# Splitting the first patch-tile load and the embedding-weight load into halves, with the first embed waiting half by half, and a shorter PE warm-up

A Trainium2 kernel in raw Bass, reviewed for correctness before it was run.

## The reference

~~~python
import numpy as np
import jax
import jax.numpy as jnp
def _softmax(x, axis=-1):
    return jax.nn.softmax(x, axis=axis)
def _gelu(x):
    return jax.nn.gelu(x, approximate=True)
def _silu(x):
    return jax.nn.silu(x)
def _sigmoid(x):
    return jax.nn.sigmoid(x)
def _layernorm(x, axis=-1, eps=1e-05):
    m = jnp.mean(x, axis=axis, keepdims=True)
    v = jnp.var(x, axis=axis, keepdims=True)
    return (x - m) / jnp.sqrt(v + eps)
def _scatter_add(tgt, idx, src, axis=0):
    return tgt.at[idx].add(src)
def _segment_sum(src, seg, n):
    return jax.ops.segment_sum(src, seg, n)
kernel_name = 'mk_vit_tower_d1_tok_img768_r4_b7b4ca'
def setup_inputs(seed: int=0):
    np.random.seed(seed)
    _w = jnp.asarray
    def _rec_inputs():
        import jax
        import jax.numpy as jnp
        _rk = jax.random.key(seed)
        x = 7.57192e-06 + 1.00007 * jax.random.normal(jax.random.fold_in(_rk, 1), (16, 3, 96, 96), jnp.float32)
        return x
    x = _rec_inputs()
    def _L0_tok_setup():
        import jax, jax.numpy as jnp
        import numpy as np
        PH, PW = (16, 16)
        key = jax.random.key(seed)
        k1, k2, k3 = jax.random.split(key, 3)
        B, C, H, Wd = (64, 3, 224, 224)
        embed_dim = 192
        input_dim = C * PH * PW
        images = jax.random.normal(k1, (B, C, H, Wd), dtype=jnp.float32)
        W = jax.random.normal(k2, (embed_dim, input_dim), dtype=jnp.float32) * 0.02
        b = jax.random.normal(k3, (embed_dim,), dtype=jnp.float32) * 0.02
        return {'images': images, 'W': W, 'b': b}
    _L0_tok_all = _L0_tok_setup()
    _L0_tok_in = {k: v for k, v in _L0_tok_all.items() if k in ('W', 'b')}
    del _L0_tok_all
    def _L0_attn_setup():
        import jax, jax.numpy as jnp
        import numpy as np
        def depthwise_conv1d(x, w, pad):
            return jax.lax.conv_general_dilated(x, w, window_strides=(1,), padding=[(pad, pad)], dimension_numbers=('NCH', 'OIH', 'NCH'), feature_group_count=x.shape[1])
        key = jax.random.key(seed)
        ks = jax.random.split(key, 6)
        B, L, D, F = (2, 512, 192, 64)
        return {'x': jax.random.normal(ks[0], (B, L, D), jnp.float32), 'w_in': jax.random.normal(ks[1], (D, 4 * D), jnp.float32) * D ** (-0.5), 'b_in': jnp.zeros((4 * D,), jnp.float32), 'w_filt': jax.random.normal(ks[2], (F, D), jnp.float32) * F ** (-0.5), 'b_filt': jnp.zeros((D,), jnp.float32), 'w_short': jax.random.normal(ks[3], (D, 1, 3), jnp.float32) * 0.5, 'b_short': jnp.zeros((D,), jnp.float32), 'w_out': jax.random.normal(ks[4], (D, D), jnp.float32) * D ** (-0.5), 'b_out': jnp.zeros((D,), jnp.float32)}
    _L0_attn_all = _L0_attn_setup()
    _L0_attn_in = {k: v for k, v in _L0_attn_all.items() if k in ('w_in', 'b_in', 'w_filt', 'b_filt', 'w_short', 'b_short', 'w_out', 'b_out')}
    del _L0_attn_all
    def _L0_ffn_setup():
        import jax, jax.numpy as jnp
        import numpy as np
        EMB = 192
        HID = 288
        NUM_EXPERTS = 8
        TOP_K = 2
        key = jax.random.key(seed)
        ks = jax.random.split(key, 8)
        s = 0.02
        x = jax.random.normal(ks[0], (4, 256, EMB), dtype=jnp.float32)
        router_w = jax.random.normal(ks[1], (EMB, NUM_EXPERTS), dtype=jnp.float32) * s
        router_b = jnp.zeros((NUM_EXPERTS,), dtype=jnp.float32)
        w1 = jax.random.normal(ks[2], (NUM_EXPERTS, EMB, HID), dtype=jnp.float32) * s
        b1 = jnp.zeros((NUM_EXPERTS, HID), dtype=jnp.float32)
        w2 = jax.random.normal(ks[3], (NUM_EXPERTS, HID, EMB), dtype=jnp.float32) * s
        b2 = jnp.zeros((NUM_EXPERTS, EMB), dtype=jnp.float32)
        return {'x': x, 'router_w': router_w, 'router_b': router_b, 'w1': w1, 'b1': b1, 'w2': w2, 'b2': b2}
    _L0_ffn_all = _L0_ffn_setup()
    _L0_ffn_in = {k: v for k, v in _L0_ffn_all.items() if k in ('router_w', 'router_b', 'w1', 'b1', 'w2', 'b2')}
    del _L0_ffn_all
    return {'x': x, 'L0_tok_W': _L0_tok_in['W'], 'L0_tok_b': _L0_tok_in['b'], 'L0_attn_w_in': _L0_attn_in['w_in'], 'L0_attn_b_in': _L0_attn_in['b_in'], 'L0_attn_w_filt': _L0_attn_in['w_filt'], 'L0_attn_b_filt': _L0_attn_in['b_filt'], 'L0_attn_w_short': _L0_attn_in['w_short'], 'L0_attn_b_short': _L0_attn_in['b_short'], 'L0_attn_w_out': _L0_attn_in['w_out'], 'L0_attn_b_out': _L0_attn_in['b_out'], 'L0_ffn_router_w': _L0_ffn_in['router_w'], 'L0_ffn_router_b': _L0_ffn_in['router_b'], 'L0_ffn_w1': _L0_ffn_in['w1'], 'L0_ffn_b1': _L0_ffn_in['b1'], 'L0_ffn_w2': _L0_ffn_in['w2'], 'L0_ffn_b2': _L0_ffn_in['b2']}
def reference(x, L0_tok_W, L0_tok_b, L0_attn_w_in, L0_attn_b_in, L0_attn_w_filt, L0_attn_b_filt, L0_attn_w_short, L0_attn_b_short, L0_attn_w_out, L0_attn_b_out, L0_ffn_router_w, L0_ffn_router_b, L0_ffn_w1, L0_ffn_b1, L0_ffn_w2, L0_ffn_b2):
    import jax
    import jax.numpy as jnp
    def _L0_tok_ref(images, W, b):
        import jax, jax.numpy as jnp
        import numpy as np
        PH, PW = (16, 16)
        B, C, H, Wd = images.shape
        Hn, Wn = (H // PH, Wd // PW)
        x = images.reshape(B, C, Hn, PH, Wn, PW)
        x = x.transpose(0, 2, 4, 1, 3, 5)
        x = x.reshape(B, Hn * Wn, C * PH * PW)
        return jnp.einsum('bnd,ed->bne', x, W) + b
    def _L0_attn_ref(x, w_in, b_in, w_filt, b_filt, w_short, b_short, w_out, b_out):
        import jax, jax.numpy as jnp
        import numpy as np
        def depthwise_conv1d(x, w, pad):
            return jax.lax.conv_general_dilated(x, w, window_strides=(1,), padding=[(pad, pad)], dimension_numbers=('NCH', 'OIH', 'NCH'), feature_group_count=x.shape[1])
        B, L, D = x.shape
        F = w_filt.shape[0]
        x_short = depthwise_conv1d(x.transpose(0, 2, 1), w_short, 1).transpose(0, 2, 1) + b_short
        proj = x @ w_in + b_in
        x_proj, z_proj, v1, v2 = jnp.split(proj, 4, axis=-1)
        z = jax.nn.silu(z_proj)
        t = jnp.arange(L, dtype=jnp.float32)[:, None]
        f = jnp.arange(F, dtype=jnp.float32)[None, :]
        pos_basis = jnp.sin(t * f / F)
        filt = (pos_basis @ w_filt + b_filt).T
        conv = depthwise_conv1d(x_proj.transpose(0, 2, 1), filt[:, None, :], L // 2)[:, :, :L]
        y = conv.transpose(0, 2, 1) * v1 * v2 * z
        return (y + x_short) @ w_out + b_out
    def _L0_ffn_ref(x, router_w, router_b, w1, b1, w2, b2):
        import jax, jax.numpy as jnp
        import numpy as np
        EMB = 192
        HID = 288
        NUM_EXPERTS = 8
        TOP_K = 2
        B, N, E = x.shape
        T = B * N
        logits = jnp.einsum('bne,ef->bnf', x, router_w) + router_b
        probs = jax.nn.softmax(logits, axis=-1)
        topk_probs, topk_idx = jax.lax.top_k(probs, TOP_K)
        flat_x = x.reshape(T, E)
        flat_idx = topk_idx.reshape(T, TOP_K)
        flat_w = topk_probs.reshape(T, TOP_K)
        gates = jnp.zeros((T, NUM_EXPERTS), dtype=x.dtype)
        gates = gates.at[jnp.arange(T)[:, None], flat_idx].add(flat_w)
        out = jnp.zeros((T, E), dtype=x.dtype)
        for e in range(NUM_EXPERTS):
            h = jax.nn.gelu(flat_x @ w1[e] + b1[e], approximate=False)
            y = h @ w2[e] + b2[e]
            out = out + y * gates[:, e:e + 1]
        return out.reshape(B, N, E)
    h = _L0_tok_ref(x, L0_tok_W, L0_tok_b)
    h = h + _L0_attn_ref(_layernorm(h, axis=-1), L0_attn_w_in, L0_attn_b_in, L0_attn_w_filt, L0_attn_b_filt, L0_attn_w_short, L0_attn_b_short, L0_attn_w_out, L0_attn_b_out)
    h = h + _L0_ffn_ref(_layernorm(h, axis=-1), L0_ffn_router_w, L0_ffn_router_b, L0_ffn_w1, L0_ffn_b1, L0_ffn_w2, L0_ffn_b2)
    return h
_drawn_inputs = setup_inputs
def setup_inputs(seed=0):
    import zlib
    import numpy as np
    out = dict(_drawn_inputs(seed))
    spreads = {'L0_attn_b_in': (0.0, 0.1),
     'L0_attn_b_filt': (0.0, 0.1),
     'L0_attn_b_short': (0.0, 0.306),
     'L0_attn_b_out': (0.0, 0.3),
     'L0_ffn_router_b': (0.0, 0.8),
     'L0_ffn_b1': (0.0, 0.8),
     'L0_ffn_b2': (0.0, 0.8)}
    factors = {'L0_ffn_router_w': 8.0, 'L0_ffn_w1': 8.0, 'L0_ffn_w2': 8.0}
    for name, (base, spread) in spreads.items():
        noise = np.random.default_rng([zlib.crc32(name.encode()), seed]).standard_normal(out[name].shape)
        drawn = base * np.exp(spread * noise) if base else spread * noise
        out[name] = jnp.asarray(drawn.astype(out[name].dtype))
    for name, factor in factors.items():
        out[name] = (out[name] * factor).astype(out[name].dtype)
    return out
~~~

## The kernel before

This version passed the check below.

Parts that the change does not touch are left out, as marked.

~~~python
import math
import concourse.bass as bass
from concourse import mybir
from contextlib import ExitStack
D = 192
DA, DB = 128, 64
IMAGES, SEQ = 16, 36
TOK = IMAGES * SEQ
TT = [(s, min(128, TOK - s)) for s in range(0, TOK, 128)]
NT = len(TT)
PIX = 768
KP = PIX // 128
PAIRS = IMAGES // 2
PTOK = 2 * SEQ
POINTS = 54
PF = 2 * POINTS
HALF = TOK // 2
HIM = IMAGES // 2
TAPS = 64
E = 8
HID = 288
HC = E * HID // 128
GATE_COL = [(192, 128), (320, 128), (448, 128), (576, 128), (704, 64)]
P_BZA, P_BZB, P_BV1A, P_BV2A, P_BV2B, P_WSA, P_WSB, P_BSA, P_BSB, P_B1 = 0, 1, 2, 3, 4, 5, 8, 11, 12, 13
NPAR = P_B1 + HC
CHUNKS = [(0, 1), (2, 3, 4)]
EPS = 1e-5
W2_STEPS = {0: 1, 1: 2, 3: 3, 5: 4, 9: 5}
LN2_STEPS = {1: 2, 2: 3, 3: 4}
ROUTE_STEP = 9
PIECES = 6
W1P = HC * 128 // PIECES
W2P = HC // PIECES
WARM = 11
GE_RING, RING = 5, 6
FOLD = [(HC - 4, HC - 3), (HC - 8, HC - 7, HC - 6)]
TR2_BANK = (4, 2, 4, 5, 4)
MERGE_BANK = (2, 3, 2, 3, 4)
G_LAG, DOWN_LAG = 2, 5
ROWS128 = dict(ident=128, tokb=D, par=NPAR, iota=E, rb=E, rw=2 * E)
ROWS65 = dict(waug=D, basis=2 * PF)
ROWS108 = dict(fwd=PF, inv=2 * PTOK)
LATE128 = dict(wo_a=D, wo_b=D, bout=D)
def columns(pack):
    at, found = 0, {}
    for name, width in pack.items():
        found[name] = slice(at, at + width)
        at += width
    return found
def build(nc, xt, tokw, win, binx, rows128, rows65, rows108, late128, b2, w1, w2, c_sel, out):
    f32, f32r, u32 = mybir.dt.float32, mybir.dt.float32r, mybir.dt.uint32
    ALU, ACT, AX = mybir.AluOpType, mybir.ActivationFunctionType, mybir.AxisListType
    ctx = ExitStack()
    with ctx:
        def sb(name, shape, dt=f32):
            return ctx.enter_context(nc.sbuf_tensor(name, shape, dt))
        def sem(name):
            return ctx.enter_context(nc.semaphore(name))
        x_s = sb("x_s", [128, KP * TOK])
        tokw_s = sb("tokw_s", [128, KP, D])
        win_s = sb("win_s", [128, 2, 4 * D])
        win_h = sb("win_h", [128, 2, 4 * D], f32r)
        win_l = sb("win_l", [128, 2, 4 * D], f32r)
        pk128 = sb("pk128", [128, sum(ROWS128.values())])
        pk65 = sb("pk65", [TAPS + 1, sum(ROWS65.values())])
        pk108 = sb("pk108", [PF, sum(ROWS108.values())])
        pkl = sb("pkl", [128, sum(LATE128.values())])
        at = columns(ROWS128)
        ident_s, tokb_s, par_s, iota_s, rb_s = (pk128[:, at[n]] for n in ("ident", "tokb", "par", "iota", "rb"))
        rw_s = pk128[:, at["rw"]].rearrange("p (a e) -> p a e", a=2)
        at = columns(ROWS65)
        waug_s = pk65[:, at["waug"]]
        basis_s = pk65[:, at["basis"]].rearrange("p (a r) -> p a r", a=2)
        at = columns(ROWS108)
        fwd_s = pk108[:PTOK + 1, at["fwd"]]
        inv_s = pk108[:, at["inv"]].rearrange("p (a t) -> p a t", a=2)
        at = columns(LATE128)
        woa_s, wob_s, bout_s = pkl[:, at["wo_a"]], pkl[:DB, at["wo_b"]], pkl[:, at["bout"]]
        rw_hl = sb("rw_hl", [128, 2, 2, E], f32r)
        stage = sb("stage", [128, PIECES, 2 * W1P])
        w1_h = sb("w1_h", [128, 2, HC * 128], f32r)
        w1_l = sb("w1_l", [128, 2, HC * 128], f32r)
        w2_hl = sb("w2_hl", [128, HC, 2, D], f32r)
        b2_s = sb("b2_s", [2 * E, D])
        b2_hl = sb("b2_hl", [2 * E, 2, D], f32r)
# ... lines 86 to 104 left out
        xp_s = win_s[:PTOK + 1, :, :].rearrange("p a n -> p (a n)").rearrange("p (g d) -> p g d", d=D)
        p_s = [x_s[:PF, n * PAIRS * D:(n + 1) * PAIRS * D].rearrange("p (g d) -> p g d", d=D) for n in range(2)]
        zs_a = sb("zs_a", [DA, 2, HALF])
        zs_b = sb("zs_b", [128, 2, HALF])
# ... lines 109 to 114 left out
        yt_b = y_b = sb("y_b", [DB, TOK])
        tokw_flat = tokw_s[:, :, :].rearrange("p a d -> p (a d)")
        outer = [[tokw_flat[:(DA, DB)[k], (2 * k + tap) * HALF:(2 * k + tap + 1) * HALF] for tap in range(2)] for k in range(2)]
        lg = sb("lg", [128, NT, E])
# ... lines 119 to 129 left out
        gt = sb("gt", [128, NT, E])
        ghl = sb("ghl", [128, NT, 2 * E])
        gT = sb("gT", [2 * E, TOK], f32r)
        CW = max(sum(TT[t][1] for t in ts) for ts in CHUNKS)
        ge, gm = (x_s[:, n * GE_RING * CW:(n + 1) * GE_RING * CW].rearrange("p (r c) -> p r c", c=CW) for n in range(2))
        gmh = sb("gmh", [128, RING, CW], f32r)
        gml = sb("gml", [128, RING, CW], f32r)
        bank = [ctx.enter_context(nc.psum_tensor(f"bank{i}", [128, 512], f32)) for i in range(8)]
        ld_tokw, ld_win, ld_128, ld_65, ld_108, ld_late, ld_b2, ld_binx, ld_sel, stored = map(
            sem, ["ld_tokw", "ld_win", "ld_128", "ld_65", "ld_108", "ld_late", "ld_b2", "ld_binx", "ld_sel", "stored"])
        ld_w1, ld_w2 = ([sem(f"ld_{n}_{q}") for q in range(PIECES)] for n in ("w1", "w2"))
        ld_x = [sem(f"ld_x{t}") for t in range(NT)]
        tok_done, spec_mm, tr_done, px_done, fwd_done, gate_mm, wo_done = map(
            sem, ["tok_done", "spec_mm", "tr_done", "px_done", "fwd_done", "gate_mm", "wo_done"])
        tr2_done, rt_done, gtr_done, up_done, gb_done, down_done, acc_done = map(
            sem, ["tr2_done", "rt_done", "gtr_done", "up_done", "gb_done", "down_done", "acc_done"])
        win_hi, w1_hi, w2_hi, sm_hi, win_lo, w1_lo, w2_lo, sm_lo = map(
            sem, ["win_hi", "w1_hi", "w2_hi", "sm_hi", "win_lo", "w1_lo", "w2_lo", "sm_lo"])
        idle_set, powers_set = sem("idle_set"), sem("powers_set")
        eps_set, lg_set, spec_ev, h_ready, hb_ready, h2_ready = map(
            sem, ["eps_set", "lg_set", "spec_ev", "h_ready", "hb_ready", "h2_ready"])
        xt_ready = sem("xt_ready")
        eps_added = [sem(f"eps_added{k}") for k in (1, 2)]
        stat, var_ready, sd_ready, rs_ready, xn_ready, hi_ready, split = (
            [sem(f"{n}{k}") for k in (1, 2)] for n in
            ("stat", "var_ready", "sd_ready", "rs_ready", "xn_ready", "hi_ready", "split"))
        px_ev, spec_mul, silu_done, gate_done, xs_mid, xs_step, yt_done = map(
            sem, ["px_ev", "spec_mul", "silu_done", "gate_done", "xs_mid", "xs_step", "yt_done"])
        inv_done, y_done = ([sem(f"{n}_{k}") for k in "ab"] for n in ("inv_done", "y_done"))
        lg_ev = [sem("lg_ev_0"), sem("lg_ev_1")]
        folded = sem("folded")
        mx_ready, dl_ready, ix_ready, best, exp_done, sum_ready, ghl_ready, gT_ready = map(
            sem, ["mx_ready", "dl_ready", "ix_ready", "best", "exp_done", "sum_ready", "ghl_ready", "gT_ready"])
        gelu_done, gm_done, gmh_done, gml_done, fin_done = map(
            sem, ["gelu_done", "gm_done", "gmh_done", "gml_done", "fin_done"])
        steps = [(c, j) for c in range(len(CHUNKS)) for j in range(HC)]
        NS = len(steps)
        def chunk_cols(c):
            s = TT[CHUNKS[c][0]][0]
            return s, sum(TT[t][1] for t in CHUNKS[c])
        def piece1(q):
            return stage[:, q, :].rearrange("p (a n) -> p a n", a=2)
        def piece2(q):
            return stage[:, q, :W2P * D].rearrange("p (j d) -> p j d", d=D)
        def transposed(b, rows):
            return bank[b][:, :256].rearrange("p (a c) -> p a c", a=2)[:, :, :rows]
        def tile_of(token):
            return token // 128
        block = ctx.enter_context(nc.Block())
        @block.sync
        def _(sp):
            def load_x(t):
                s, n = TT[t]
                sp.dma_start(x_s[:, KP * s:KP * (s + n)], xt[:, KP * s:KP * (s + n)]).then_inc(ld_x[t], 16)
            load_x(0)
            load_x(1)
            load_x(2)
            sp.dma_start(win_s[:, :, :], win).then_inc(ld_win, 16)
            load_x(3)
            load_x(4)
            for q in range(PIECES):
                sp.dma_start(stage[:, q, :], w1[:, q, :]).then_inc(ld_w1[q], 16)
            sp.wait_ge(win_lo, 2)
            sp.dma_start(xp_s[PTOK:PTOK + 1, :, :], binx.partition_broadcast(PAIRS).rearrange("(o g) d -> o g d", o=1)).then_inc(ld_binx, 16)
            for q in range(PIECES):
                sp.wait_ge(w1_lo, q + 1)
                sp.dma_start(stage[:, q, :W2P * D], w2[:, q, :]).then_inc(ld_w2[q], 16)
            for t, (s, n) in enumerate(TT):
                sp.wait_ge(fin_done, t + 1)
                sp.dma_start(out[s:s + n, :], o_s[:n, t, :]).then_inc(stored, 16)
            sp.wait_ge(stored, 16 * NT)
        @block.gpsimd
        def _(pool):
            g = nc.gpsimd
            g.memset(eps_s[:, :], EPS).then_inc(eps_set, 1)
            g.memset(lg[:, :, :], 0.0).then_inc(lg_set, 1)
            g.memset(minus_half[:, :], -0.5)
            g.memset(euler[:, :], math.e).then_inc(powers_set, 1)
            pool.dma_start(sel_r[:, :], c_sel).then_inc(ld_sel, 16)
            def low_w1(q):
                pool.wait_ge(w1_hi, q + 1)
                c = slice(q * W1P, (q + 1) * W1P)
                g.tensor_tensor(w1_l[:, :, c], piece1(q), w1_h[:, :, c].bitcast(f32), ALU.subtract).then_inc(w1_lo, 1)
            def low_w2(q):
                pool.wait_ge(w2_hi, q + 1)
                c = slice(q * W2P, (q + 1) * W2P)
                g.tensor_tensor(w2_hl[:, c, 1, :], piece2(q), w2_hl[:, c, 0, :].bitcast(f32), ALU.subtract).then_inc(w2_lo, 1)
            def with_bias(t):
                rows = TT[t][1]
                pool.wait_ge(h_ready, t + 1)
                g.tensor_tensor(hb_s[:rows, t, :], h_s[:rows, t, :], bout_s[:rows, :], ALU.add).then_inc(hb_ready, 1)
            for k in range(2):
                pool.wait_ge(win_hi, k + 1)
                g.tensor_tensor(win_l[:, k, :], win_s[:, k, :], win_h[:, k, :].bitcast(f32), ALU.subtract).then_inc(win_lo, 1)
            pool.wait_ge(sm_hi, 2)
            g.tensor_tensor(rw_hl[:, :, 1, :], rw_s, rw_hl[:, :, 0, :].bitcast(f32), ALU.subtract).then_inc(sm_lo, 1)
            g.tensor_tensor(b2_hl[:, 1, :], b2_s[:, :], b2_hl[:, 0, :].bitcast(f32), ALU.subtract).then_inc(sm_lo, 1)
            low_w1(0)
            def inverse_deviation(n, t):
                rows = TT[t][1]
                pool.wait_ge(var_ready[n], t + 1)
                g.tensor_scalar(mv[n][:rows, t, 1:2], mv[n][:rows, t, 1:2], EPS, None, ALU.add).then_inc(eps_added[n], 1)
                pool.wait_ge(eps_added[n], 1 if n == 0 else t + 1)
                g.tensor_tensor(rs[n][:rows, t:t + 1], mv[n][:rows, t, 1:2], minus_half[:rows, :], ALU.pow).then_inc(rs_ready[n], 1)
            def exponentials(c):
                ts = CHUNKS[c]
                w = slice(ts[0], ts[-1] + 1)
                pool.wait_ge(dl_ready, c + 1)
                g.tensor_tensor(ex[:, w, :], euler[:, :len(ts) * E].rearrange("p (t e) -> p t e", e=E), dl[:, w, :], ALU.pow).then_inc(exp_done, 1)
            def short(h):
                im = slice(h * HIM, (h + 1) * HIM)
                for tap in range(2):
                    for k, xs in enumerate((xs_a, xs_b)):
                        sv = xs[:, :].rearrange("p (b l) -> p b l", l=SEQ)[:, im, :]
                        ov = outer[k][tap].rearrange("p (b l) -> p b l", l=SEQ)
                        if tap == 0:
                            pool.wait_ge(xs_mid, 2 * h + k + 1)
                            dst, src = sv[:, :, 1:], ov[:, :, :-1]
                        else:
                            pool.wait_ge(xs_step, 4 * h + k + 1)
                            dst, src = sv[:, :, :-1], ov[:, :, 1:]
                        g.tensor_tensor(dst, dst, src, ALU.add).then_inc(xs_step, 1)
            pool.wait_ge(powers_set, 1)
            inverse_deviation(0, NT - 1)
            low_w1(1)
            pool.wait_ge(ld_late, 16)
            with_bias(0)
            with_bias(1)
            short(0)
            low_w1(2)
            low_w1(3)
            with_bias(2)
            with_bias(3)
            inverse_deviation(1, 0)
            inverse_deviation(1, 1)
            short(1)
            with_bias(4)
            low_w1(4)
            low_w1(5)
            low_w2(0)
            low_w2(1)
            low_w2(2)
            inverse_deviation(1, 2)
            inverse_deviation(1, 3)
            low_w2(3)
            inverse_deviation(1, 4)
            low_w2(4)
            low_w2(5)
            exponentials(1)
        @block.scalar
        def _(act):
            act.dma_start(tokw_s[:, :, :], tokw).then_inc(ld_tokw, 16)
            act.dma_start(pk128[:, :], rows128).then_inc(ld_128, 16)
            act.dma_start(pk65[:, :], rows65).then_inc(ld_65, 16)
            act.dma_start(pk108[:, :], rows108).then_inc(ld_108, 16)
            act.dma_start(b2_s[:, :], b2).then_inc(ld_b2, 16)
            act.dma_start(pkl[:, :], late128).then_inc(ld_late, 16)
            def cut_high(dst, src, done):
                nc.scalar.activation(dst, src, ACT.Copy).then_inc(done, 1)
            def deviation(t):
                rows = TT[t][1]
                act.wait_ge(var_ready[0], t + 1)
                nc.scalar.activation(sd[0][:rows, t:t + 1], mv[0][:rows, t, 1:2], ACT.Sqrt,
                                     bias=eps_s[:rows, :]).then_inc(sd_ready[0], 1)
            def high_w1(q):
                act.wait_ge(ld_w1[q], 16)
                cut_high(w1_h[:, :, q * W1P:(q + 1) * W1P], piece1(q), w1_hi)
            def high_w2(q):
                act.wait_ge(ld_w2[q], 16)
                cut_high(w2_hl[:, q * W2P:(q + 1) * W2P, 0, :], piece2(q), w2_hi)
            def cut_tile(n, t, done, b):
                s, rows = TT[t]
                act.wait_ge(done, t + 1)
                nc.scalar.activation(xth[:, :, s:s + rows], transposed(b, rows), ACT.Copy).then_inc(hi_ready[n], 1)
            def keep(t, b):
                s, rows = TT[t]
                nc.scalar.activation(xt32[:, :, s:s + rows], transposed(b, rows), ACT.Copy).then_inc(xt_ready, 1)
            tables = [ACT.Sqrt, ACT.Silu, ACT.Exp, ACT.Gelu]
            def load_table(function):
                nc.scalar.activation(scrap[:, tables.index(function)][:, None], eps_s[:, :], function)
            def filter_spectrum():
                act.wait_ge(spec_mm, 1)
                nc.scalar.activation(spec_s[:, :, :], bank[5][:PF, :2 * D].rearrange("p (a d) -> p a d", a=2),
                                     ACT.Copy).then_inc(spec_ev, 1)
            def exponentials(c):
                ts = CHUNKS[c]
                w = slice(ts[0], ts[-1] + 1)
                act.wait_ge(dl_ready, c + 1)
                nc.scalar.activation(ex[:, w, :], dl[:, w, :], ACT.Exp).then_inc(exp_done, 1)
            act.wait_ge(eps_set, 1)
            load_table(ACT.Sqrt)
            deviation(0)
            act.wait_ge(ld_win, 16)
            cut_high(win_h[:, 0, :], win_s[:, 0, :], win_hi)
            deviation(1)
            cut_high(win_h[:, 1, :], win_s[:, 1, :], win_hi)
            cut_tile(0, 0, tr_done, 2)
            keep(0, 2)
            deviation(2)
            filter_spectrum()
            cut_tile(0, 1, tr_done, 3)
            keep(1, 3)
            act.wait_ge(ld_128, 16)
            act.wait_ge(ld_b2, 16)
            cut_high(rw_hl[:, :, 0, :], rw_s, sm_hi)
            cut_high(b2_hl[:, 0, :], b2_s[:, :], sm_hi)
# ... lines 336 to 341 left out
            def taps(h):
                act.wait_ge(xt_ready, (3, NT)[h])
                if h == 0:
                    act.wait_ge(tok_done, NT)
                else:
                    act.wait_ge(xs_step, 4)
                c = slice(h * HALF, (h + 1) * HALF)
                for k, (xs, x, w, bias, rows) in enumerate(((xs_a, xt32[:, 0], P_WSA, P_BSA, DA),
                                                            (xs_b, xt32[:DB, 1], P_WSB, P_BSB, DB))):
# ... lines 351 to 354 left out
            def project(p):
                act.wait_ge(px_done, p + 1)
                nc.scalar.activation(xp_s[:PTOK, 2 * p:2 * p + 2, :], bank[4][:PTOK, :2 * D].rearrange("p (a d) -> p a d", a=2),
                                     ACT.Copy).then_inc(px_ev, 1)
            def silu_a(h):
                act.wait_ge(gate_mm, 5 * h + 1)
                nc.scalar.activation(zs_a[:, h, :], bank[6 + (5 * h) % 2][:, :HALF], ACT.Silu,
                                     bias=par_s[:, P_BZA:P_BZA + 1]).then_inc(silu_done, 1)
            def silu_b(h):
                act.wait_ge(gate_mm, 5 * h + 2)
                nc.scalar.activation(zs_b[64:128, h, :], bank[6 + (5 * h + 1) % 2][0:64, :HALF], ACT.Silu,
                                     bias=par_s[0:64, P_BZB:P_BZB + 1]).then_inc(silu_done, 1)
# ... lines 367 to 390 left out
            def gelu(i):
                c, j = steps[i]
                w = chunk_cols(c)[1]
                act.wait_ge(up_done, i + 1)
                if i >= GE_RING:
                    act.wait_ge(gm_done, i - GE_RING + 1)
                nc.scalar.activation(ge[:, i % GE_RING, :w], bank[6 + i % 2][:, :w], ACT.Gelu,
                                     bias=par_s[:, P_B1 + j:P_B1 + j + 1]).then_inc(gelu_done, 1)
            def high(i):
                w = chunk_cols(steps[i][0])[1]
                act.wait_ge(gm_done, i + 1)
                if i >= RING:
                    act.wait_ge(down_done, i - RING + 1)
                nc.scalar.activation(gmh[:, i % RING, :w], gm[:, i % GE_RING, :w], ACT.Copy).then_inc(gmh_done, 1)
            for i in range(NS + G_LAG):
# ... lines 406 to 415 left out
        def _(dve):
# ... lines 417 to 432 left out
            def normalise(n, t, src):
                rows = TT[t][1]
                if n == 0 and t < NT - 1:
                    dve.wait_ge(sd_ready[0], t + 1)
                    v.reciprocal(rs[n][:rows, t:t + 1], sd[n][:rows, t:t + 1]).then_inc(rs_ready[n], 1)
# ... lines 438 to 443 left out
            def cut(n, t):
                s, rows = TT[t]
                c = slice(s, s + rows)
                dve.wait_ge(hi_ready[n], t + 1)
                if n == 0:
# ... lines 449 to 480 left out
            def mix(h, k):
                c = slice(h * HALF, (h + 1) * HALF)
                y, g, r = ((y_a, g_a, DA), (y_b, g_b, DB))[k]
                dve.wait_ge(inv_done[k], h + 1)
                dve.wait_ge(gate_done, 4 * h + 3 + k)
                v.tensor_tensor(y[:, c], bank[k][:r, :HALF], g[:, h, :], ALU.mult).then_inc(y_done[k], 1)
            def add_short(h, k):
                c = slice(h * HALF, (h + 1) * HALF)
                yt, y, xs = ((yt_a, y_a, xs_a), (yt_b, y_b, xs_b))[k]
                dve.wait_ge(y_done[k], h + 1)
# ... lines 491 to 497 left out
            def logits(c):
                ts = CHUNKS[c]
                n, w = len(ts), slice(ts[0], ts[-1] + 1)
                dve.wait_ge(lg_set, 1)
                dve.wait_ge(rt_done, c + 1)
                groups = ((128, ts),) if c == 0 else ((128, ts[:-1]), (TT[-1][1], ts[-1:]))
                for part in range(2):
                    for k, (rows, tiles) in enumerate(groups):
                        g, m = slice(tiles[0], tiles[-1] + 1), len(tiles)
                        src = bank[5][:rows, :2 * E * NT].rearrange("p (t a e) -> p t a e", a=2, e=E)[:, g, part]
                        other = lg[:rows, g, :] if part else rb_s[:rows, None, :].broadcast_to([rows, m, E])
# ... lines 509 to 527 left out
            def gate_values(c):
                ts = CHUNKS[c]
                n, w = len(ts), slice(ts[0], ts[-1] + 1)
                dve.wait_ge(exp_done, c + 1)
                v.reduce_sum(se[:, w], ex[:, w, :], axis=AX.X).then_inc(sum_ready, 1)
# ... lines 533 to 619 left out
            for i in range(NS + 1):
                if i - 5 in LN2_STEPS:
                    cut(1, LN2_STEPS[i - 5])
                if i < NS:
                    weigh(i)
                for c in range(len(CHUNKS)):
                    for k in range(len(CHUNKS[c])):
                        if i == c * HC + FOLD[c][k] + DOWN_LAG - G_LAG - 1:
                            fold(c, k)
                if i == HC + DOWN_LAG - G_LAG - 1:
                    finish(0)
                if i >= 1:
                    low(i - 1)
                if i == 1:
                    residual(2)
                    residual(3)
                    residual(4)
                if i in LN2_STEPS:
                    stats(1, (LN2_STEPS[i],), h2_s)
                if i - 1 in LN2_STEPS:
                    normalise(1, LN2_STEPS[i - 1], h2_s)
                if i == ROUTE_STEP:
                    logits(1)
                if i == ROUTE_STEP + 4:
                    gate_values(1)
                if i == ROUTE_STEP + 6:
                    gates_down(1)
            finish(1)
        @block.tensor
        def _(pe):
            mm = nc.tensor.matmul
            def five(dst, rows, cols, n, w_h, w_l, x_side, start=True, stop=True):
                terms = ((xth[:, 0], w_h[:, 0]), (xth[:, 0], w_l[:, 0]), (xtl, w_h[:, 0]),
                         (xth[:, 1], w_h[:, 1]), (xth[:, 1], w_l[:, 1]))
                for k, (x, w) in enumerate(terms):
                    a, b = x[:, rows], w[:, cols]
                    if x_side == "moving":
                        a, b = b, a
                    last = mm(dst, a, b, start=start and k == 0, stop=stop and k == len(terms) - 1)
                return last
            pe.wait_ge(idle_set, 1)
            for _ in range(WARM):
                mm(bank[7][:, :], idle[:, :128], idle[:, :], start=True, stop=True)
            def filter_spectrum():
                pe.wait_ge(ld_65, 16)
                for k in range(2):
                    last = mm(bank[5][:PF, k * D:(k + 1) * D], basis_s[:, k, :], waug_s, start=True, stop=True)
                last.then_inc(spec_mm, 1)
            def embed(t):
                s, n = TT[t]
                pe.wait_ge(ld_x[t], 16)
                if t >= 2:
                    pe.wait_ge(h_ready, t - 1)
                for k in range(KP):
                    last = mm(bank[t % 2][:n, :D], x_s[:, KP * s + k * n:KP * s + (k + 1) * n], tokw_s[:, k, :],
                              start=k == 0, stop=k == KP - 1)
                last.then_inc(tok_done, 1)
            def transpose(n, t, b, done):
                rows = TT[t][1]
                pe.wait_ge(xn_ready[n], 2 * t + 2)
                if n == 1 and t == 3:
                    pe.wait_ge(gT_ready, 1)
                if n == 1 and t == 0:
                    pe.wait_ge(px_ev, 4)
                if n == 0 and t >= 2:
                    pe.wait_ge(xt_ready, t - 1)
                if n == 1 and t == 1:
                    pe.wait_ge(h2_ready, 2)
                if n == 1 and t >= 2:
                    pe.wait_ge(split[1], 2 * (t - 1))
                dst = transposed(b, rows)
                nc.tensor.transpose(dst[:, 0], xn[:rows, t, 0:DA], ident_s[:rows, :rows])
                nc.tensor.transpose(dst[:, 1], xn[:rows, t, DA:], ident_s[:rows, :rows]).then_inc(done, 1)
            def project(p):
                pe.wait_ge(split[0], 2 * (tile_of((2 * p + 2) * PTOK - 1) + 1))
                if p == 0:
                    pe.wait_ge(win_lo, 2)
                else:
                    pe.wait_ge(px_ev, p)
                for q in range(2):
                    g = 2 * p + q
                    last = five(bank[4][:PTOK, q * D:(q + 1) * D], slice(g * PTOK, (g + 1) * PTOK), slice(0, D), 0,
                                win_h, win_l, "stationary")
                last.then_inc(px_done, 1)
            def forward(p):
                pe.wait_ge(px_ev, p + 1)
                if p == 0:
                    pe.wait_ge(ld_binx, 16)
                    pe.wait_ge(ld_108, 16)
                    pe.wait_ge(spec_ev, 1)
                else:
                    pe.wait_ge(spec_mul, 2 * p)
                mm(bank[5][:PF, :2 * D], fwd_s, xp_s[:, 2 * p:2 * p + 2, :], start=True, stop=True).then_inc(fwd_done, 1)
            def gate(h, m):
                i = 5 * h + m
                if m == 0:
                    pe.wait_ge(split[0], 2 * (tile_of((h + 1) * HALF - 1) + 1))
                if i == 0:
                    pe.wait_ge(win_lo, 2)
                if i >= 2:
                    j = i - 2
                    if j % 5 == 0:
                        pe.wait_ge(silu_done, 2 * (j // 5) + 1)
                    else:
                        pe.wait_ge(gate_done, 4 * (j // 5) + j % 5)
                c0, w = GATE_COL[m]
                five(bank[6 + i % 2][:w, :HALF], slice(h * HALF, (h + 1) * HALF), slice(c0, c0 + w), 0,
                     win_h, win_l, "moving").then_inc(gate_mm, 1)
            def inverse(h, k, pairs=range(PAIRS // 2)):
# ... lines 729 to 772 left out
            def up(i):
                c, j = steps[i]
                s, w = chunk_cols(c)
                if i == 0:
                    pe.wait_ge(gate_done, 8)
                if i >= 2:
                    pe.wait_ge(gelu_done, i - 1)
                if c == 0 and j % 3 == 0:
                    pe.wait_ge(w1_lo, j // 3 + 1)
                five(bank[6 + i % 2][:, :w], slice(s, s + w), slice(j * 128, (j + 1) * 128), 1, w1_h, w1_l,
                     "moving").then_inc(up_done, 1)
            def spread(i):
                c, j = steps[i]
                s, w = chunk_cols(c)
                if i == 0:
                    pe.wait_ge(ld_sel, 16)
                if i < 2:
                    pe.wait_ge(y_done[(i + 1) % 2], 2)
                if j == 0:
                    pe.wait_ge(gT_ready, c + 1)
                if i >= 2:
                    pe.wait_ge(gm_done, i - 1)
                mm(bank[(i + 1) % 2][:, :w], sel_r[:, j * 128:(j + 1) * 128], gT[:, s:s + w], start=True,
                   stop=True).then_inc(gb_done, 1)
            def down(i):
                c, j = steps[i]
                s0 = chunk_cols(c)[0]
                pe.wait_ge(gmh_done, i + 1)
                pe.wait_ge(gml_done, i + 1)
                if c == 0 and j % 3 == 0:
                    pe.wait_ge(w2_lo, j // 3 + 1)
                if j == 0:
                    if c == 0:
                        pe.wait_ge(h2_ready, NT)
                    else:
                        pe.wait_ge(fin_done, len(CHUNKS[0]))
                r = i % RING
                for k, t in enumerate(CHUNKS[c]):
                    s, n = TT[t]
                    acc, both = bank[2 + k][:n, :D], bank[2 + k][:n, :2 * D]
                    rows = slice(s - s0, s - s0 + n)
                    if j == 0:
                        mm(both, gT[:, s:s + n], b2_hl[:, :, :], start=True, stop=False)
                    if j < FOLD[c][k]:
                        mm(both, gmh[:, r, rows], w2_hl[:, j, :, :], start=False, stop=False)
                    else:
                        if j == FOLD[c][k]:
                            pe.wait_ge(folded, 2 * t + 2)
                        mm(acc, gmh[:, r, rows], w2_hl[:, j, 0, :], start=j == FOLD[c][k], stop=False)
                        mm(acc, gmh[:, r, rows], w2_hl[:, j, 1, :], start=False, stop=False)
                    last = mm(acc, gml[:, r, rows], w2_hl[:, j, 0, :], start=False, stop=j in (FOLD[c][k] - 1, HC - 1))
                    if j == HC - 1 and k < len(CHUNKS[c]) - 1:
                        last.then_inc(acc_done, 1)
                last.then_inc(down_done, 1)
            pe.wait_ge(ld_tokw, 16)
            embed(0)
            embed(1)
            embed(2)
            pe.wait_ge(ld_128, 16)
            transpose(0, 0, 2, tr_done)
            filter_spectrum()
            transpose(0, 1, 3, tr_done)
            embed(3)
            transpose(0, 2, 2, tr_done)
            embed(4)
            project(0)
            gate(0, 0)
            transpose(0, 3, 3, tr_done)
            gate(0, 1)
            project(1)
            transpose(0, 4, 2, tr_done)
            forward(0)
            gate(0, 2)
            gate(0, 3)
            forward(1)
            gate(0, 4)
            project(2)
            gate(1, 0)
            inverse(0, 0)
            inverse(0, 1)
            forward(2)
            gate(1, 1)
            project(3)
            merge(0)
            merge(1)
            forward(3)
            gate(1, 2)
            gate(1, 3)
            inverse(1, 1)
            transpose(1, 0, TR2_BANK[0], tr2_done)
            transpose(1, 1, TR2_BANK[1], tr2_done)
            gate(1, 4)
            inverse(1, 0, range(0, 2))
            logits(0)
            inverse(1, 0, range(2, PAIRS // 2))
            for i in range(NS + DOWN_LAG):
                if i < NS:
                    up(i)
                if i == 1:
                    gates_across(0)
                if i == 3:
                    spread(i - G_LAG)
                    merge(2)
                    merge(3)
                    merge(4)
                elif G_LAG <= i < NS:
                    spread(i - G_LAG)
                if i >= DOWN_LAG:
                    down(i - DOWN_LAG)
                if i >= NS - 1 and i < NS - 1 + G_LAG:
                    spread(i - 1)
                if i - 5 in LN2_STEPS:
# ... lines 885 to 890 left out
def constants():
# ... lines 892 to 908 left out
    for b in range(2):
        rows, cols = slice(b * SEQ, (b + 1) * SEQ), slice(b * POINTS, (b + 1) * POINTS)
        fwd[rows, cols] = trig.T
        inv[cols, 0, rows] = first
# ... lines 913 to 915 left out
    sel = np.tile((np.arange(E)[:, None] == expert[None, :]), (2, 1))
    made = dict(basis=basis.reshape(TAPS + 1, -1), fwd=fwd, inv=inv.reshape(PF, -1), ident=np.eye(128),
                iota=np.tile(np.arange(E), (128, 1)), sel=sel)
    return {n: np.ascontiguousarray(a, dtype=np.float32) for n, a in made.items()}
def kernel(x, L0_tok_W, L0_tok_b, L0_attn_w_in, L0_attn_b_in, L0_attn_w_filt, L0_attn_b_filt,
# ... lines 921 to 927 left out
    a = {k: np.asarray(v) for k, v in locals().items() if k == "x" or k.startswith("L0_")}
    patches = a["x"].reshape(IMAGES, 3, 6, 16, 6, 16).transpose(1, 3, 5, 0, 2, 4).reshape(KP, 128, TOK)
    xt = np.concatenate([patches[:, :, s:s + n].transpose(1, 0, 2).reshape(128, KP * n) for s, n in TT], 1)
    order = np.concatenate([np.arange(0, D), D + np.arange(DA), D + np.arange(DA, D), 2 * D + np.arange(DA, D),
                            2 * D + np.arange(DA), 3 * D + np.arange(DA), 3 * D + np.arange(DA, D)])
# ... lines 933 to 953 left out
    def all_rows(row):
        return np.tile(row, (128, 1))
    arrays = dict(
        xt=xt, tokw=a["L0_tok_W"].T.reshape(KP, 128, D).transpose(1, 0, 2), win=np.stack([win_a, win_b], 1), binx=b_in[:D],
        rows128=pack(128, ROWS128, ident=const["ident"], tokb=all_rows(a["L0_tok_b"]), par=par, iota=const["iota"],
                     rb=all_rows(a["L0_ffn_router_b"]), rw=np.concatenate([rw_a, rw_b], 1)),
# ... lines 960 to 967 left out
    args = [nc.dram_tensor(k, v.shape, mybir.dt.from_np(v.dtype), kind="ExternalInput").ap() for k, v in arrays.items()]
    out = nc.dram_tensor("out", (TOK, D), mybir.dt.float32, kind="ExternalOutput").ap()
# ... lines 970 to 973 left out
~~~

## The change

The change starts the first patch-embedding matmuls sooner. The load of token tile 0 and the load of the embedding weights are each issued as two DMAs, and `embed(0)` begins its first three K-chunks once the first halves are in. It waits for the second halves before the fourth K-chunk. The PE warm-up is cut from 11 to 9 idle matmuls to match the earlier data.

~~~diff
--- before.py
+++ after.py
@@ -30,9 +30,9 @@
 ROUTE_STEP = 9
 PIECES = 6
 W1P = HC * 128 // PIECES
 W2P = HC // PIECES
-WARM = 11
+WARM = 9
 GE_RING, RING = 5, 6
 FOLD = [(HC - 4, HC - 3), (HC - 8, HC - 7, HC - 6)]
 TR2_BANK = (4, 2, 4, 5, 4)
 MERGE_BANK = (2, 3, 2, 3, 4)
@@ -177,12 +177,14 @@
             return token // 128
         block = ctx.enter_context(nc.Block())
         @block.sync
         def _(sp):
-            def load_x(t):
+            def load_x(t, halves=(0, 1)):
                 s, n = TT[t]
-                sp.dma_start(x_s[:, KP * s:KP * (s + n)], xt[:, KP * s:KP * (s + n)]).then_inc(ld_x[t], 16)
-            load_x(0)
+                c = slice(KP * s + halves[0] * KP // 2 * n, KP * s + (halves[-1] + 1) * KP // 2 * n)
+                sp.dma_start(x_s[:, c], xt[:, c]).then_inc(ld_x[t], 16)
+            load_x(0, (0,))
+            load_x(0, (1,))
             load_x(1)
             load_x(2)
             sp.dma_start(win_s[:, :, :], win).then_inc(ld_win, 16)
             load_x(3)
@@ -277,9 +279,10 @@
             low_w2(5)
             exponentials(1)
         @block.scalar
         def _(act):
-            act.dma_start(tokw_s[:, :, :], tokw).then_inc(ld_tokw, 16)
+            act.dma_start(tokw_s[:, :KP // 2, :], tokw[:, :KP // 2, :]).then_inc(ld_tokw, 16)
+            act.dma_start(tokw_s[:, KP // 2:, :], tokw[:, KP // 2:, :]).then_inc(ld_tokw, 16)
             act.dma_start(pk128[:, :], rows128).then_inc(ld_128, 16)
             act.dma_start(pk65[:, :], rows65).then_inc(ld_65, 16)
             act.dma_start(pk108[:, :], rows108).then_inc(ld_108, 16)
             act.dma_start(b2_s[:, :], b2).then_inc(ld_b2, 16)
@@ -667,11 +670,16 @@
                 last.then_inc(spec_mm, 1)
             def embed(t):
                 s, n = TT[t]
                 pe.wait_ge(ld_x[t], 16)
+                if t == 0:
+                    pe.wait_ge(ld_tokw, 16)
                 if t >= 2:
                     pe.wait_ge(h_ready, t - 1)
                 for k in range(KP):
+                    if t == 0 and k == KP // 2:
+                        pe.wait_ge(ld_x[0], 32)
+                        pe.wait_ge(ld_tokw, 32)
                     last = mm(bank[t % 2][:n, :D], x_s[:, KP * s + k * n:KP * s + (k + 1) * n], tokw_s[:, k, :],
                               start=k == 0, stop=k == KP - 1)
                 last.then_inc(tok_done, 1)
             def transpose(n, t, b, done):
@@ -823,9 +831,8 @@
                     last = mm(acc, gml[:, r, rows], w2_hl[:, j, 0, :], start=False, stop=j in (FOLD[c][k] - 1, HC - 1))
                     if j == HC - 1 and k < len(CHUNKS[c]) - 1:
                         last.then_inc(acc_done, 1)
                 last.then_inc(down_done, 1)
-            pe.wait_ge(ld_tokw, 16)
             embed(0)
             embed(1)
             embed(2)
             pe.wait_ge(ld_128, 16)
~~~

## The check

The check is the build for the chip, then a run in the instruction-level simulator with its race detector on. The run must end, and the outputs must be finite and agree with the reference within bounds. The ways it can end:

A. it passes
B. a data race: two accesses to the same memory (SBUF, PSUM or DRAM) that nothing orders, a PSUM bank conflict among them
C. a semaphore race: a wait that different increments can meet, or an increment or clear that is not ordered with a wait and can change what the wait sees
D. deadlock or hang: instructions wait on each other for ever, whether the build finds the cycle, the simulator stops, or the run times out
E. NaN or inf turns up in an output or on the way
F. wrong values: finite, but they differ from the reference by more than the check allows
G. a read of memory that was never written or still holds another tile's data, or an access out of bounds
H. the build refuses the kernel: no space, an operand or instruction that the hardware rules do not allow, or a check of the builder such as low-precision accumulation
I. the chip stops the program with an error

## The review, before the run

**Slices.** `KP` is 6 and tile 0 has `s=0, n=128`.
- `load_x(0, (0,))` gives columns 0 to 384, and `load_x(0, (1,))` gives 384 to 768. The default `(0, 1)` gives the old full range.
- Chunk k of tile 0 sits at `k*128`, so k=0..2 lie in the first half and k=3..5 in the second.
- `tokw_s[:, :3, :]` and `tokw_s[:, 3:, :]` match the same k split. The halves do not overlap and nothing is left unwritten. Safe.

**Totals.** `ld_x[0]` now ends at 32, and so does `ld_tokw`. The largest waits are 32, so neither can hang. `ld_x[1..4]` still receive one DMA each and are waited at 16. The global `pe.wait_ge(ld_tokw, 16)` is gone, but PE runs `embed(0)` first, so every later embed follows the wait for 32.

**Reuse of the buffers.** `tokw_s` is reused as `outer`. The visible `taps(0)` code waits `act.wait_ge(tok_done, NT)`, which follows both full waits on PE. `x_s` is reused for `p_s`, `ge` and `gm`, much later than the same waits. At 32 every increment has to be in, so the second waits order everything behind them. Safe.

**Accumulation.** The group in `bank[0]` keeps `start=k == 0` and `stop=k == KP - 1`. The waits in the middle of the group are on the same engine, and nothing else writes that bank between them. Safe.

**Warm-up.** `WARM = 9` only shortens a run of `start=True` matmuls into `bank[7]`. No count depends on it.

**Least trusted: the waits for 16.** Two DMAs now increment one semaphore while both are in flight. SP issues `load_x(0, (0,))` and `load_x(0, (1,))` with no wait between them, each with `.then_inc(ld_x[t], 16)`. ACT does the same with the two `tokw_s` halves on `ld_tokw`. PE then runs `pe.wait_ge(ld_x[t], 16)` and `pe.wait_ge(ld_tokw, 16)` and reads only the first halves.

The value 16 does not identify the first DMA. The Trainium skill's DMA page, "DMA: Bandwidth & Descriptors", says a transfer runs on up to 16 engines that finish independently, each posting +1. It warns that two in-flight DMAs on one semaphore can satisfy the first threshold before the first has fully landed.

With 128 partitions, all 16 engines are used by each half. If eight engines finish both halves while the other eight have finished neither, `ld_x[0]` reads 16. Half the partitions of columns 0..383 are then still unwritten when the k=0 matmul reads them. Issuing both from the same queue does not order their completions.

Nothing else closes this gap. The waits for 32 come at `k == KP // 2`, after three matmuls have already read.

The rest of the visible kernel avoids this pattern. `ld_w1` and `ld_w2` are lists with one semaphore per piece, and `ld_x` has one per tile. `stored` is shared by five DMAs but is waited only at its full total of `16 * NT`. The new intermediate wait on a shared DMA semaphore is the first in the visible code.

A race detector should report a wait that increments of either DMA can meet. It might instead describe the result as an unordered read of `x_s` or `tokw_s`. The kernel passes only if the detector treats DMAs of one queue as completing in order. If so, the simulated values would be right.

**Numerics.** The K order and operands are unchanged, so the results are the same whenever the data is present.

Chances: A 0.23, B 0.09, C 0.63, D 0.01, E 0.01, F 0.005, G 0.015, H 0.005, I 0.005.

Forecast: C

## The result

The version failed with a semaphore race.

~~~text
SemaphoreRace: PE (I-1002) waits for semaphore $122 ld_x0 >= 16, which can be met by SP (I-52) (incremented it to 16) and also by SP (I-53) (incremented it to 32): on hardware the wait may pass after either.
~~~

## The repair

A later version passed the same check. Against the failing version:

~~~diff
--- before.py
+++ after.py
@@ -25,19 +25,19 @@
 NPAR = P_B1 + HC
 CHUNKS = [(0, 1), (2, 3, 4)]
 EPS = 1e-5
 W2_STEPS = {0: 1, 1: 2, 3: 3, 5: 4, 9: 5}
 LN2_STEPS = {1: 2, 2: 3, 3: 4}
 ROUTE_STEP = 9
 PIECES = 6
 W1P = HC * 128 // PIECES
 W2P = HC // PIECES
-WARM = 9
+WARM = 8
 GE_RING, RING = 5, 6
 FOLD = [(HC - 4, HC - 3), (HC - 8, HC - 7, HC - 6)]
 TR2_BANK = (4, 2, 4, 5, 4)
 MERGE_BANK = (2, 3, 2, 3, 4)
 G_LAG, DOWN_LAG = 2, 5
 ROWS128 = dict(ident=128, tokb=D, par=NPAR, iota=E, rb=E, rw=2 * E)
 ROWS65 = dict(waug=D, basis=2 * PF)
 ROWS108 = dict(fwd=PF, inv=2 * PTOK)
 LATE128 = dict(wo_a=D, wo_b=D, bout=D)
@@ -132,18 +132,19 @@
         gT = sb("gT", [2 * E, TOK], f32r)
         CW = max(sum(TT[t][1] for t in ts) for ts in CHUNKS)
         ge, gm = (x_s[:, n * GE_RING * CW:(n + 1) * GE_RING * CW].rearrange("p (r c) -> p r c", c=CW) for n in range(2))
         gmh = sb("gmh", [128, RING, CW], f32r)
         gml = sb("gml", [128, RING, CW], f32r)
         bank = [ctx.enter_context(nc.psum_tensor(f"bank{i}", [128, 512], f32)) for i in range(8)]
         ld_tokw, ld_win, ld_128, ld_65, ld_108, ld_late, ld_b2, ld_binx, ld_sel, stored = map(
             sem, ["ld_tokw", "ld_win", "ld_128", "ld_65", "ld_108", "ld_late", "ld_b2", "ld_binx", "ld_sel", "stored"])
         ld_w1, ld_w2 = ([sem(f"ld_{n}_{q}") for q in range(PIECES)] for n in ("w1", "w2"))
+        ld_x0_rest, ld_tokw_rest = sem("ld_x0_rest"), sem("ld_tokw_rest")
         ld_x = [sem(f"ld_x{t}") for t in range(NT)]
         tok_done, spec_mm, tr_done, px_done, fwd_done, gate_mm, wo_done = map(
             sem, ["tok_done", "spec_mm", "tr_done", "px_done", "fwd_done", "gate_mm", "wo_done"])
         tr2_done, rt_done, gtr_done, up_done, gb_done, down_done, acc_done = map(
             sem, ["tr2_done", "rt_done", "gtr_done", "up_done", "gb_done", "down_done", "acc_done"])
         win_hi, w1_hi, w2_hi, sm_hi, win_lo, w1_lo, w2_lo, sm_lo = map(
             sem, ["win_hi", "w1_hi", "w2_hi", "sm_hi", "win_lo", "w1_lo", "w2_lo", "sm_lo"])
         idle_set, powers_set = sem("idle_set"), sem("powers_set")
         eps_set, lg_set, spec_ev, h_ready, hb_ready, h2_ready = map(
@@ -175,19 +176,20 @@
             return bank[b][:, :256].rearrange("p (a c) -> p a c", a=2)[:, :, :rows]
         def tile_of(token):
             return token // 128
         block = ctx.enter_context(nc.Block())
         @block.sync
         def _(sp):
             def load_x(t, halves=(0, 1)):
                 s, n = TT[t]
                 c = slice(KP * s + halves[0] * KP // 2 * n, KP * s + (halves[-1] + 1) * KP // 2 * n)
-                sp.dma_start(x_s[:, c], xt[:, c]).then_inc(ld_x[t], 16)
+                done = ld_x0_rest if halves == (1,) else ld_x[t]
+                sp.dma_start(x_s[:, c], xt[:, c]).then_inc(done, 16)
             load_x(0, (0,))
             load_x(0, (1,))
             load_x(1)
             load_x(2)
             sp.dma_start(win_s[:, :, :], win).then_inc(ld_win, 16)
             load_x(3)
             load_x(4)
             for q in range(PIECES):
                 sp.dma_start(stage[:, q, :], w1[:, q, :]).then_inc(ld_w1[q], 16)
@@ -201,19 +203,18 @@
                 sp.dma_start(out[s:s + n, :], o_s[:n, t, :]).then_inc(stored, 16)
             sp.wait_ge(stored, 16 * NT)
         @block.gpsimd
         def _(pool):
             g = nc.gpsimd
             g.memset(eps_s[:, :], EPS).then_inc(eps_set, 1)
             g.memset(lg[:, :, :], 0.0).then_inc(lg_set, 1)
             g.memset(minus_half[:, :], -0.5)
             g.memset(euler[:, :], math.e).then_inc(powers_set, 1)
-            pool.dma_start(sel_r[:, :], c_sel).then_inc(ld_sel, 16)
             def low_w1(q):
                 pool.wait_ge(w1_hi, q + 1)
                 c = slice(q * W1P, (q + 1) * W1P)
                 g.tensor_tensor(w1_l[:, :, c], piece1(q), w1_h[:, :, c].bitcast(f32), ALU.subtract).then_inc(w1_lo, 1)
             def low_w2(q):
                 pool.wait_ge(w2_hi, q + 1)
                 c = slice(q * W2P, (q + 1) * W2P)
                 g.tensor_tensor(w2_hl[:, c, 1, :], piece2(q), w2_hl[:, c, 0, :].bitcast(f32), ALU.subtract).then_inc(w2_lo, 1)
             def with_bias(t):
@@ -245,18 +246,19 @@
                         sv = xs[:, :].rearrange("p (b l) -> p b l", l=SEQ)[:, im, :]
                         ov = outer[k][tap].rearrange("p (b l) -> p b l", l=SEQ)
                         if tap == 0:
                             pool.wait_ge(xs_mid, 2 * h + k + 1)
                             dst, src = sv[:, :, 1:], ov[:, :, :-1]
                         else:
                             pool.wait_ge(xs_step, 4 * h + k + 1)
                             dst, src = sv[:, :, :-1], ov[:, :, 1:]
                         g.tensor_tensor(dst, dst, src, ALU.add).then_inc(xs_step, 1)
+            pool.dma_start(sel_r[:, :], c_sel).then_inc(ld_sel, 16)
             pool.wait_ge(powers_set, 1)
             inverse_deviation(0, NT - 1)
             low_w1(1)
             pool.wait_ge(ld_late, 16)
             with_bias(0)
             with_bias(1)
             short(0)
             low_w1(2)
             low_w1(3)
@@ -275,19 +277,19 @@
             inverse_deviation(1, 3)
             low_w2(3)
             inverse_deviation(1, 4)
             low_w2(4)
             low_w2(5)
             exponentials(1)
         @block.scalar
         def _(act):
             act.dma_start(tokw_s[:, :KP // 2, :], tokw[:, :KP // 2, :]).then_inc(ld_tokw, 16)
-            act.dma_start(tokw_s[:, KP // 2:, :], tokw[:, KP // 2:, :]).then_inc(ld_tokw, 16)
+            act.dma_start(tokw_s[:, KP // 2:, :], tokw[:, KP // 2:, :]).then_inc(ld_tokw_rest, 16)
             act.dma_start(pk128[:, :], rows128).then_inc(ld_128, 16)
             act.dma_start(pk65[:, :], rows65).then_inc(ld_65, 16)
             act.dma_start(pk108[:, :], rows108).then_inc(ld_108, 16)
             act.dma_start(b2_s[:, :], b2).then_inc(ld_b2, 16)
             act.dma_start(pkl[:, :], late128).then_inc(ld_late, 16)
             def cut_high(dst, src, done):
                 nc.scalar.activation(dst, src, ACT.Copy).then_inc(done, 1)
             def deviation(t):
                 rows = TT[t][1]
@@ -671,20 +673,20 @@
             def embed(t):
                 s, n = TT[t]
                 pe.wait_ge(ld_x[t], 16)
                 if t == 0:
                     pe.wait_ge(ld_tokw, 16)
                 if t >= 2:
                     pe.wait_ge(h_ready, t - 1)
                 for k in range(KP):
                     if t == 0 and k == KP // 2:
-                        pe.wait_ge(ld_x[0], 32)
-                        pe.wait_ge(ld_tokw, 32)
+                        pe.wait_ge(ld_x0_rest, 16)
+                        pe.wait_ge(ld_tokw_rest, 16)
                     last = mm(bank[t % 2][:n, :D], x_s[:, KP * s + k * n:KP * s + (k + 1) * n], tokw_s[:, k, :],
                               start=k == 0, stop=k == KP - 1)
                 last.then_inc(tok_done, 1)
             def transpose(n, t, b, done):
                 rows = TT[t][1]
                 pe.wait_ge(xn_ready[n], 2 * t + 2)
                 if n == 1 and t == 3:
                     pe.wait_ge(gT_ready, 1)
                 if n == 1 and t == 0:
~~~

## Which parts matter

Each of these was run through the same check:

- the repair without its part at lines 34 to 34 (from `WARM = 9`) of the failing version: passed the check
- the repair without its part at lines 210 to 210 (from `pool.dma_start(sel_r[:, :], c_sel).then_inc(ld_sel, 16)`) of the failing version: failed with a data race ("RaceCondition: Single-core race (core 0) / WRITE(sel_r) without proper synchronization with prior op WRITE(sel_r) that updates ld_sel to 16, but this WRITE only waited on ld_sel >= 0. Both are SDMA packets (numbered per (queue, engine) ring, over the whole run, in the order their producers registered them): prior is packets on SWDGE queue 0 (qPoolDynamic) engines 0,1,2,3,4,5,6,7,8,9,10,11,12,13,14,15 (#0 on engine 0); current is packets on SWDGE queue 0 (qPoolDynamic) engines 0,1,2,3,4,5,6,7,8,9,10,11,12,13,14,15 (#1 on engine 0): same ring (engine 0), b")
- the repair without its part at lines 254 to 254 (from `pool.wait_ge(powers_set, 1)`) of the failing version: deadlocked ("DeadlockException: Deadlock detected! / simulate(): machine quiescent with 22 timeline(s) still parked — deadlock: /   core 0 I-1277: parked on SemWait { wait: SyncWait { sync_type: semaphore, id: 108, ant_name: Some("ld_sel"), wait_mode: sem_ge_imm, wait_value: Some(16), wait_reg: None }, receive_overhead_ns: 12 }")
- the repair without its part at lines 284 to 681 (from `act.dma_start(tokw_s[:, KP // 2:, :], tokw[:, KP // 2:, :]).then_inc(l`) of the failing version: failed with a semaphore race ("SemaphoreRace: PE (I-1002) waits for semaphore $100 ld_tokw >= 16, which can be met by Activation (I-184) (incremented it to 16) and also by Activation (I-185) (incremented it to 32): on hardware the wait may pass after either.")
- only the part of the repair at lines 34 to 34 (from `WARM = 9`) of the failing version: failed with a semaphore race, as before
- only the part of the repair at lines 141 to 141 (from `ld_x = [sem(f"ld_x{t}") for t in range(NT)]`) of the failing version: failed with a semaphore race, as before

## Why

**The fault.** The change gives tile 0 two loads on one semaphore. `load_x(0, (0,))` and `load_x(0, (1,))` both end in `.then_inc(ld_x[t], 16)` with `t` equal to 0, and SP issues them back to back with no wait between.

PE then runs `pe.wait_ge(ld_x[t], 16)` in `embed(0)` and starts the first three K-chunks. These chunks read columns 0 to 383 of `x_s`, which the first load writes and the second does not.

The wait asks for "16 in total" but is meant as "the first load is done". After the first load the total is 16, and after both it is 32. Either load's increments can therefore carry the count past the threshold.

That is the tool's message: `ld_x0 >= 16` can be met by SP (I-52), which brings the count to 16, and by SP (I-53), which brings it to 32. The Trainium skill's page "DMA: Bandwidth & Descriptors" gives the mechanism. Up to 16 engines each add one to the semaphore and finish independently, and issuing from one queue does not order two transfers' completions. Eight engines finishing both halves also make 16 while the other eight have finished neither.

The later `pe.wait_ge(ld_x[0], 32)` is sound as a total, since all increments are needed. It comes at `k == KP // 2`, after chunks 0 to 2 have already been read.

The weights have the same fault. Both halves of `tokw_s` increment `ld_tokw`, and PE waits for 16 before chunk 0. The failing run names only `ld_x0`. The repair without its part from the second `tokw_s` load to the waits inside `embed` failed with the same kind of race on `ld_tokw >= 16`, met by two Activation DMAs.

**What cures it.** The repair declares `ld_x0_rest` and `ld_tokw_rest`. The second half of tile 0 goes to `ld_x0_rest` through `done = ld_x0_rest if halves == (1,) else ld_x[t]`. The second half of the weights increments `ld_tokw_rest`. The waits in the middle of the K loop become `>= 16` on these two.

Each of the four semaphores now counts one DMA, so 16 can only mean that this DMA has landed. This orders the reads in fact and does not merely quiet the check. The declarations alone (the part at line 141) failed as before, since nothing used them. The `load_x` edit was not run by itself.

**What has nothing to do with it.** The repair without `WARM = 8` passed, and that part alone failed as before.

Moving the `sel_r` load later in the Pool program is a separate edit. Each half of the move needs the other:
- Keeping the old line beside the new one made two unordered DMA writes to `sel_r`, hence the data race.
- Dropping the old line without adding the new one left no increment of `ld_sel`. An instruction then parked on `ld_sel` at 16 for ever; the only such wait in view is the one in `spread` at `i == 0`.

These two failures come from splitting the move. They do not show that the move was needed. The version before the change passed with the load at its old place. The repair without the whole move was not run.

**What stays open.** The failing run stopped at the race, so nothing shows whether its simulated outputs would have been right. No run shows how often a chip would pass the wait early.

## On a chip

It could do harm on a chip: the wait can pass with part of the first half of `x_s` or `tokw_s` not yet landed, so the first matmuls could read stale bytes and `bank[0]` could hold a wrong embedding. This rests on the Trainium skill's page "DMA: Bandwidth & Descriptors", which reports stale partitions on trn2 when two DMAs in flight shared one semaphore; this kernel was not run on a chip.

## The review in hindsight

The review named the cause and the right letter. The deciding step was "The value 16 does not identify the first DMA." It checked that the two DMAs were in flight together, worked out eight engines finishing both halves as a total of 16, and saw that the waits for 32 come after three matmuls have read.

It also separated the sound use, a wait for the full total as with `stored`, from the unsound one, a wait in between. It put `ld_tokw` under the same charge as `ld_x[0]`. The failing run named only `ld_x0`, and the run without the `tokw_s` part of the repair confirmed the second.

The chance left for a pass rested on a detector that takes DMAs of one queue as completing in order. The message shows that this check does not.

## What to carry to other kernels

When one DMA is split so that a consumer can start on the first piece, give each piece its own semaphore. While several DMAs on one semaphore are in flight, a count below the full total of all that can have added to it does not say which of them has landed, even when one engine issues them in order. After such a split, list for each wait every DMA that can add to that semaphore before the wait passes. Look for siblings too: here the same split was made on two tensors, and with the second `x_s` load moved to its own semaphore but the `tokw_s` part left out, the check reported `ld_tokw`.
